# A change to a kernel

A Trainium2 kernel in Tile. Each change is traced through the code before it is run; then its result is given, and at the end why.

## The kernel

This version passes the check below. Parts that the changes do not touch are left out, as marked.

~~~python
from contextlib import ExitStack
import concourse.bass as bass
import concourse.tile as tile
from concourse import mybir
from concourse._compat import with_exitstack
F32 = mybir.dt.float32
I32 = mybir.dt.int32
U32 = mybir.dt.uint32
AF = mybir.ActivationFunctionType
ALU = mybir.AluOpType
AX = mybir.AxisListType
PSUM = bass.MemoryType.PSUM
B, D, C, NH, DH, KC = 4, 256, 1024, 16, 64, 4
HP = NH // 2
TC, TH, TE = 32, 16, 8
TP = 2 * TC
BL = 256
NE, NF = 8, 512
P = 128
RW = D + 8
TOK, DIF, FIRST, WHO = D, D + 1, D + 2, D + 4
CLIP = 5.0
SAFE = 4.99
SILU_MIN = -0.28
DOUBTS = 32
# ... lines 26 to 32 stand in the diff
    ("ident", P), ("iota8", NE), ("mask", HP * DH), ("sel", TH * P), ("zw", P + TH - 1), ("bones", 2),
):
    _C[_name] = (_at, _at + _w)
    _at += _w
C_COLS = _at
C_SHORT = P + NE
def apart(tc, later, earlier):
    tc.declare_no_dep(later.ins, earlier.ins, reason="rows of different tokens or places")
def behind(tc, later, *earlier):
    for one in earlier:
        tc.add_manual_dep(
            later.ins,
            one.ins.name,
            mybir.DependencyInfo(mybir.DependencyClass.Sync, mybir.DependencyReason.DATA),
            reason="rows written there",
        )
# ... lines 49 to 53 left out
def modulation(tc, a, modt, run, modc=None):
# ... lines 55 to 58 left out
    with tc.tile_pool(name="m_sb", bufs=1) as mp, tc.tile_pool(
# ... lines 60 to 111 left out
def layernorm(nc, modt, eps):
    def norm_mod(pool, x, shift, scale, name, eng=None):
# ... lines 114 to 116 left out
        mv = pool.tile([P, 2], F32, name=f"{name}_mv")
        nc.vector.bn_aggr(mv, st)
        rs = pool.tile([P, 1], F32, name=f"{name}_rs")
# ... lines 120 to 128 left out
def adaln_block(ctx: ExitStack, tc: tile.TileContext, a: dict, out: bass.AP):
    nc = tc.nc
    nch = a["x"].shape[0]
    x1_dram = nc.dram_tensor("x1_scratch", [nch, P, D], F32, kind="Internal").ap()
# ... lines 133 to 145 left out
    rt = Routes(nc, cst, nch, con, ones, modt)
    chunks(tc, a, nch, con, ones, modt, modc, x1_dram, rt, out)
    blocks(tc, a, nch, con, modt, rt, out)
    with tc.tile_pool(name="n_ps", bufs=1, space=PSUM) as pp:
        ps = pp.tile([1, 1], F32, name="ps_ok")
        nc.tensor.matmul(ps, lhsT=rt.ok[:, 0:1], rhs=ones[:, 0:1], start=True, stop=True)
# ... lines 152 to 156 left out
class Routes:
    def __init__(self, nc, pool, nch, con, ones, modt):
        self.room = nch * P + BL
        dram = lambda name, shape: nc.dram_tensor(name, shape, F32, kind="Internal").ap()
        self.rows = dram("rows_scratch", [NE * self.room + BL, RW])
        self.gates = dram("gates_scratch", [B, D])
        self.nb = 2 * nch * P // BL + NE - 1
        self.next = pool.tile([P, NE], F32, name="next")
        nc.vector.tensor_scalar(self.next, con["iota8"], float(self.room), None, ALU.mult)
        self.before = pool.tile([P, P], F32, name="before")
        nc.vector.tensor_tensor_scan(self.before, ones, con["ident"], 0.0, ALU.mult, ALU.add)
        nc.vector.tensor_tensor(self.before, self.before, con["ident"], ALU.subtract)
        self.zero = pool.tile([P, RW], F32, name="zero_row")
# ... lines 170 to 172 left out
        self.tok, at, self.mark, self.line = toks[:, 0:1], toks[:, 1:2], toks[0:1, 2:3], toks[:, 3:4]
# ... lines 174 to 186 left out
        self.of = pool.tile([P, self.nb], F32, name="of_all")
        self.pad = pool.tile([P, 2, self.nb], F32, name="pad_all")
        self.ok = pool.tile([P, 2], F32, name="ok")
        self.nc, self.pool, self.nch, self.iota8 = nc, pool, nch, con["iota8"]
        self.sent = []
# ... lines 192 to 197 left out
    def plan(self, room):
        nc, pool, nch, iota8 = self.nc, self.pool, self.nch, self.iota8
        NB = self.nb
        NJ = nch * P // BL
        OVER = 1.0 / BL
        at = 0
# ... lines 204 to 232 left out
        of = self.of
# ... lines 234 to 243 left out
        nc.vector.scalar_tensor_tensor(off, off, float(BL), base, op0=ALU.mult, op1=ALU.add)
# ... lines 245 to 252 left out
        row = small("row", NB)
        nc.vector.tensor_reduce(row, pick, AX.X, ALU.add)
        nc.vector.scalar_tensor_tensor(row, iota, float(BL), row, op0=ALU.mult, op1=ALU.add)
# ... lines 256 to 266 left out
    def pads(self):
        nc, of, iota8, pick, NB = self.nc, self.of, self.iota8, self.pick, self.nb
        nch, small = self.nch, self.small
        some = small("some", 2, NE)
        nc.vector.tensor_scalar(some, self.free, 0.0, float(-nch * P), ALU.max, ALU.add)
        for s in range(2):
            nc.vector.tensor_tensor(
                pick,
                of.unsqueeze(2).to_broadcast([P, NB, NE]),
                iota8.unsqueeze(1).to_broadcast([P, NB, NE]),
                ALU.is_equal,
            )
            nc.vector.tensor_tensor(
                pick, pick, some[:, s].unsqueeze(1).to_broadcast([P, NB, NE]), ALU.mult
# ... lines 281 to 283 left out
def chunks(ctx, tc, a, nch, con, ones, modt, modc, x1_dram, rt, out):
    nc = tc.nc
    GA, SB, CB = 0, 1, 2
    ident, iota8 = con["ident"], con["iota8"]
    npair = nch // 2
    wp = ctx.enter_context(tc.tile_pool(name="c_w", bufs=1))
    bp = ctx.enter_context(tc.tile_pool(name="c_buf", bufs=1))
# ... lines 291 to 299 stand in the diff
    def take(pool, shape, name, tag=None, bufs=1, **more):
        tag = tag or name
        assert is_open.get(tag, 0) < bufs, tag
        is_open[tag] = is_open.get(tag, 0) + 1
        if bufs > 1:
            more["bufs"] = bufs
        return pool.tile(shape, F32, name=name, tag=tag, **more)
    def close(*tags):
        for tag in tags:
            is_open[tag] -= 1
            assert is_open[tag] >= 0, tag
    def need(*what):
        assert done.issuperset(what), what
    banks = [0]
    def bank(shape, name):
        banks[0] += 1
        return ps_g.tile(shape, F32, name=name, tag="g")
    half_p = lambda p: slice(p * 64, p * 64 + 64)
    quads = [slice(b * 32, b * 32 + 32) for b in range(B)]
# ... lines 319 to 324 left out
    conv = weight("conv", (P, 3, HP, KC + 1), nc.sync)
# ... lines 326 to 328 left out
    for p in range(2):
        for x in range(2):
            nc.scalar.dma_start(
                w_o[half_p(p)].rearrange("q (h x) d -> q x h d", x=2)[:, x],
                a["w_o"][half_p(x), :, p],
            )
        nc.sync.dma_start(b_gt[half_p(p)], a["b_g"][0, p].rearrange("(h i) -> i h", i=DH))
    bias = wp.tile([1, 2, 2, 2, HP], F32, name="bias")
    for par in range(2):
# ... lines 338 to 343 stand in the diff
    nc.gpsimd.memset(eye, 0.0)
    nc.gpsimd.memset(eye[:, 0 :: TC + 1], 1.0)
    diag = lambda z: z.rearrange("p t s -> p (t s)")[:, 0 : TC * TC : TC + 1]
    zero = bp.tile([P, TC], F32, name="zero")
    nc.gpsimd.memset(zero, 0.0)
    root = bp.tile([P, TC], F32, name="root")
    nc.gpsimd.memset(root, -0.5)
    T_all = bp.tile([P, 4, TE * (TC + 1)], F32, name="T")
    nc.gpsimd.memset(T_all, 0.0)
    T = T_all.rearrange("p x y -> p (x y)")[:, : TC * TC].rearrange("p (s t) -> p s t", t=TC)
    T_blocks = T_all[:, :, : TE * TC].rearrange("p x (s t) -> p x s t", t=TC)
    T_diag = T_all.rearrange("p x y -> p (x y)")[:, : TC * TC : TC + 1]
    hT = [bp.tile([P, 2, 2, B, KC - 1 + TC], F32, name=f"hT{i}") for i in range(2)]
    nc.gpsimd.memset(hT[0][:, :, 0, :, : KC - 1], 0.0)
    def statistics(rows):
        n = len(rows)
        mv = take(s1, [P, n, 2], "mv", padded_shape=[P, 8, 2])
        for i, x in enumerate(rows):
            st = s1.tile([P, 6], F32, name="st")
            nc.vector.bn_stats(st, x)
# ... lines 364 to 373 stand in the diff
        if name == "ln2_h":
            h = rt.h[turn[0] % 2]
            turn[0] += 1
        else:
            h = take(s2, [P, D], name, bufs=2)
        nc.scalar.activation(h[:, :D], x, AF.Identity, scale=stat[0], bias=stat[1])
# ... lines 380 to 384 left out
    def routing(chunks, hs):
        for (c, _), line in zip(chunks, hs):
            h = line[:, :D]
            ps = bank([P, 2, P], "ps_h2")
# ... lines 389 to 411 left out
            one = take(s1, [P, 2, NE], "one")
            nc.vector.tensor_tensor(
                one,
                iota8.unsqueeze(1).to_broadcast([P, 2, NE]),
                idf.unsqueeze(2).to_broadcast([P, 2, NE]),
# ... lines 417 to 419 left out
            nc.vector.tensor_tensor(both, one[:, 0], one[:, 1], ALU.add)
# ... lines 421 to 426 left out
            nc.gpsimd.tensor_tensor(free, free, left, ALU.add)
            yield
            ps = bank([P, 2, NE], "ps_rk")
# ... lines 430 to 443 stand in the diff
            nc.vector.tensor_copy(at, to)
            yield
            for k in range(2):
                one = nc.gpsimd.indirect_dma_start(
                    out=rt.rows,
                    out_offset=bass.IndirectOffsetOnAxis(ap=at[:, k : k + 1], axis=0),
                    in_=line,
                    in_offset=None,
# ... lines 452 to 457 stand in the diff
                nc.gpsimd.memset(rt.mark, 0.0)
            yield
    x_of = {}
    def load_x(c):
        x_of[c] = take(s3, [P, D], "x", bufs=9)
        for there, here in by_batch(a["x"][c], x_of[c]):
            nc.sync.dma_start(here, there)
    def load_kq(hp):
        w = s3.tile([P, 2, 2, P], F32, name="w_kq")
        for x, i in ((KK, 0), (QC, 1)):
# ... lines 468 to 476 stand in the diff
    w_next, v_next = [], []
    by_p = lambda z: z.rearrange("q (p x h) t -> q p x h t", p=2, x=2)
    def project(w, h_t, x, hp, o):
        ps = bank([P, 2 * B, KC - 1 + TC], "ps_q")
        for dc in range(2):
            nc.tensor.matmul(
                ps.rearrange("p y t -> p (y t)"),
                lhsT=w[:, dc],
                rhs=h_t[:, dc].rearrange("p x b t -> p (x b t)"),
                start=(dc == 0),
                stop=(dc == 1),
# ... lines 488 to 499 stand in the diff
    def idle(n):
        for _ in range(n):
            yield
    class Pair:
        def __init__(self, g, x, newer, after):
            self.g, self.x, self.newer, self.after = g, x, newer, after
            self.h_t = hT[g % 2]
        def rows(self):
            xs, after = self.newer or [], self.after
            rows = xs + [x for _, x in after]
            self.old = []
            if rows:
                stat = statistics(rows)
# ... lines 513 to 521 left out
            hs = [normed(x, stat(i), "ln1_h") for i, x in enumerate(xs)]
# ... lines 523 to 535 left out
        def decays(self):
            h_t = self.h_t
            need(("h", self.g))
            ps = bank([P, 2, 2, 2, HP], "ps_ab")
            nc.tensor.matmul(
# ... lines 541 to 545 left out
                skip_group_check=True,
            )
            for par in range(2):
                for dc in range(2):
                    for b, q in enumerate(quads):
                        nc.tensor.matmul(
# ... lines 552 to 556 left out
                            skip_group_check=True,
# ... lines 558 to 584 left out
            self.a_t = take(s2, [P, 2, TC], "a_t", bufs=3)
# ... lines 586 to 591 left out
            done.add(("dec", self.g))
            yield
        def keys_and_queries(self):
            need(("h", self.g), ("halo", self.g))
            kq = self.kq = take(s2, [P, 2, HP, 2, B, TC], "kq", bufs=2)
# ... lines 597 to 605 stand in the diff
                        if i and hp == HP - 1:
                            done.add(("kq", self.g))
                        yield
        def values(self):
            need(("h", self.g), ("halo", self.g))
            self.v = []
# ... lines 612 to 622 stand in the diff
                        ps,
                        lhsT=wg[:, dc],
                        rhs=self.h_t[:, dc, :, :, KC - 1 :].rearrange("p x b t -> p (x b) t"),
# ... lines 626 to 628 left out
                nc.scalar.activation(
                    gate[:, hp].rearrange("p x b t -> p (x b t)"),
                    ps.rearrange("p y t -> p (y t)"),
                    AF.Silu,
                    bias=b_gt[:, hp : hp + 1],
# ... lines 634 to 642 stand in the diff
            kend = self.kend = []
            kmax = take(s1, [P, 32], "kmax")
            for par in range(2):
                kend.append(take(s3, [P, HP, 2, DH], "kend", bufs=3))
                for x in range(2):
                    need(("kq", self.g))
                    hs = slice(4 * x, 4 * x + 4)
                    ps = bank([P, 4, 2, DH], "ps_kt")
                    for i in range(4):
                        nc.tensor.transpose(
                            ps[:, i].rearrange("q p j -> q (p j)"),
                            self.kq[:, 0, 4 * x + i, par].rearrange("q b t -> q (b t)"),
                            ident,
                        )
                    pick = lambda z: z.rearrange("q (p x h) -> q x h p", p=2, x=2)[:, par, hs]
# ... lines 658 to 677 left out
        def triangle(self):
            g, kq, dec, gam = self.g, self.kq, self.dec, self.gam
            need(("kq", g), ("dec", g))
            kk_r = self.kk_r = take(s1, [P, 32, TC], "kk_r")
            dq = self.dq = take(s2, [P, 32, TC], "dq", bufs=2)
# ... lines 683 to 757 left out
            for x in range(2):
                at = [slice(x * TH + y * TE, x * TH + (y + 1) * TE) for y in range(2)]
# ... lines 760 to 786 left out
            Tt = self.Tt = take(s2, [P, 32, TC], "Tt", bufs=2)
# ... lines 788 to 802 left out
        def scaled(self):
            g, kq = self.g, self.kq
# ... lines 805 to 812 left out
            for w in (1, 0):
                for par in range(2):
# ... lines 815 to 824 left out
                    if w == 1:
                        last = take(s3, [P, B, HP], "last", bufs=3)
                        nc.gpsimd.tensor_copy(last.rearrange("q b h -> q h b"), sc[:, :, :, TC - 1])
                        self.last.append(last)
                    close(("kk", "kk_r")[par])
                    if (w, par) == (0, 1):
                        done.add(("scaled", g))
                    yield
        def below(self):
            need(("Tr", self.g))
            kd, Tn, Tr, Tt = self.kd, self.Tn, self.Tr, self.Tt
            ps = bank([P, 32, TH], "ps_t1")
            at = banks[0]
            for n in range(32):
                for q in quads:
# ... lines 840 to 846 stand in the diff
            yield
            ps = bank([P, 32, TH], "ps_t2")
            at = banks[0]
            for n in range(32):
                for q in quads:
                    nc.tensor.matmul(
                        ps[q.start : q.start + TH, n],
                        lhsT=low[q, n],
                        rhs=Tr[q, n],
                        start=True,
                        stop=True,
# ... lines 858 to 864 stand in the diff
                nc.scalar.copy(Tt[top, :, TH:], ps[top])
            done.add(("T", self.g))
            yield
# ... lines 868 to 872 left out
    def in_halves(o, z):
        for x in range(2):
            nc.gpsimd.tensor_copy(
                o[:, x].rearrange("q (h p y) -> q h p y", p=2, y=2),
                z.rearrange("q (p x h) -> q x h p", p=2, x=2)[:, x]
                .unsqueeze(3).to_broadcast([P, HP, 2, 2]),
            )
    def to_channels(g, hs):
        h_t = hT[g % 2]
        if g > 0:
            nc.gpsimd.tensor_copy(h_t[:, :, 0, :, : KC - 1], hT[1 - g % 2][:, :, 1, :, TC:])
        ps = bank([P, 2, 2, B, TC], "ps_h")
        for par, h in enumerate(hs):
# ... lines 886 to 890 left out
        for dc in range(2):
            for b in range(B):
                nc.scalar.activation(
                    h_t[:, dc, :, b, KC - 1 :],
                    ps[:, dc, :, b],
                    AF.Identity,
                    scale=modc[:, dc, 1, b : b + 1],
                    bias=modc[:, dc, 0, b : b + 1],
                )
        done.add(("h", g))
    def halo(g):
        h_t = hT[g % 2]
        nc.gpsimd.tensor_copy(h_t[:, :, 1, :, : KC - 1], h_t[:, :, 0, :, TC:])
        done.add(("halo", g))
# ... lines 905 to 1074 stand in the diff
            yield
            nc.gpsimd.tensor_tensor(x1, x1, add, ALU.add)
            close("Tr")
            nc.sync.dma_start(x1_dram[c], x1)
            finished.append((c, x1))
            yield
            nc.sync.dma_start(
# ... lines 1082 to 1089 stand in the diff
                apply_absolute_value=True,
            )
            for b, q in enumerate(quads):
                nc.sync.dma_start(
                    rt.u_dram[b][:, c * TC : (c + 1) * TC].rearrange("n t i -> t n i"),
                    u[q].rearrange("q h p (y i) -> q (h p y) i", y=2),
                )
            close("u")
            yield
            grow = take(s1, [P, 2, 32], "grow")
            nc.vector.tensor_tensor(
                grow,
                most.rearrange("q n z -> q z n"),
                self.pair.k_twice[:, par].unsqueeze(1).to_broadcast([P, 2, 32]),
                ALU.mult,
            )
            close("most")
            grow_t = take(s1, [P, 2, TC], "grow_t")
            nc.vector.transpose(
                grow_t.rearrange("q z t -> q (z t)"), grow.rearrange("q z n -> q (z n)")
            )
            close("grow")
            yield
            for z in range(2):
                at = c * TC
                nc.vector.tensor_tensor_scan(
                    rt.peak[:, z, at + 1 : at + 1 + TC], self.pair.a_t[:, par], grow_t[:, z],
                    rt.peak[:, z, at : at + 1], ALU.mult, ALU.add,
                )
            close("grow_t")
            if par == 1:
                close("a_t", "k_twice")
# ... lines 1122 to 1131 stand in the diff
            if name in streams:
                next(streams[name], None)
        for left in streams.values():
            for _ in left:
                pass
    def preparing(pair):
        return dict(
            n=pair.rows(),
            r=pair.routes(),
            d=pair.decays(),
            k=pair.keys_and_queries(),
            v=pair.values(),
            t=pair.triangle(),
            h=pair.rows_of_k(),
            s=pair.scaled(),
        )
    def sent(chunks, last):
        while True:
            if chunks:
                stat = statistics([x for _, x in chunks])
                yield
                hs = [normed(x, stat(i), "ln2_h") for i, (_, x) in enumerate(chunks)]
                close("rs", "nm")
                yield
                for h in hs:
                    modulated(h)
                yield
                yield from routing(chunks, hs)
                if chunks[-1][0] == last:
                    return
            while not finished:
                yield
            chunks = [finished.pop(0)]
    def loads(first):
        for c in range(first, min(first + 2, nch)):
            load_x(c)
            yield
# ... lines 1169 to 1181 stand in the diff
    )
# ... lines 1183 to 1189 stand in the diff
    close("rs", "nm")
    to_channels(0, hs)
    halo(0)
    newer = [x_of.pop(2 + par) for par in range(2)] if npair > 1 else None
    now = Pair(0, now_x, newer, [])
# ... lines 1195 to 1203 stand in the diff
            newer = [x_of.pop(2 * g + 4 + par) for par in range(2)] if g + 2 < npair else None
            now = Pair(g + 1, x, newer, after)
            streams.update(preparing(now))
            work(streams, PLAN)
        else:
            sending = sent(after, nch - 2)
            for i, name in enumerate(name for name in PLAN if name in streams):
                next(streams[name], None)
                if i % 2:
                    next(sending, None)
# ... lines 1214 to 1220 stand in the diff
    room = take(s2, [P, NH * 2 * TC * B], "plan", tag="kq", bufs=2)
    rt.plan(room)
    for _ in bounds:
        pass
    rt.pads()
    close("kq")
    ok = rt.ok
    ext = s1.tile([P, 2], F32, name="ext")
    nul = S.rearrange("p b h i -> p (b h i)")
    nc.scalar.activation(nul, nul, AF.Identity, scale=0.0, accum_out=ext[:, 1:2])
# ... lines 1231 to 1235 left out
def steps(ctx, tc, a, nch, ones, eps, x1_dram):
    nc = tc.nc
    SA, CA, GA = 0, 1, 2
    wp = ctx.enter_context(tc.tile_pool(name="a_w", bufs=1))
# ... lines 1240 to 1242 left out
    ident, mask, bones, zw = con["ident"], con["mask"], con["bones"], con["zw"]
# ... lines 1244 to 1247 left out
    bp = ctx.enter_context(tc.tile_pool(name="a_buf", bufs=1))
    sp = ctx.enter_context(tc.tile_pool(name="a_tmp", bufs=1))
# ... lines 1250 to 1252 left out
    ps_y = ctx.enter_context(tc.tile_pool(name="a_psy", bufs=1, space=PSUM))
    ps_k = ctx.enter_context(tc.tile_pool(name="a_psk", bufs=1, space=PSUM))
    ps_m = ctx.enter_context(tc.tile_pool(name="a_psm", bufs=2, space=PSUM))
# ... lines 1256 to 1270 left out
    S = [bp.tile([P, HP, DH], F32, name=f"S{b}") for b in range(B)]
    aS = [bp.tile([P, HP, DH], F32, name=f"aS{b}") for b in range(B)]
    ext = bp.tile([P, 3, HP, B, KC - 1 + TC], F32, name="ext")
    kq = [bp.tile([P, TH + half, P], F32, name=f"kq{half}") for half in range(2)]
# ... lines 1275 to 1284 left out
    def pre(i):
# ... lines 1286 to 1296 left out
        ps_s = ps_m.tile([P, 2 * NH], F32, name="ps_s", tag="m")
        nc.tensor.matmul(ps_s, lhsT=ones, rhs=b_ab, start=True, stop=False)
# ... lines 1299 to 1315 left out
        for hp in range(HP):
# ... lines 1317 to 1327 left out
            for w in range(3):
                taps = conv[:, w, hp]
# ... lines 1330 to 1353 left out
        for hp in range(HP):
# ... lines 1355 to 1365 left out
        ps_t = ps_m.tile([NH, 3, P], F32, name="ps_t", tag="m")
# ... lines 1367 to 1372 left out
        for hp in range(HP):
# ... lines 1374 to 1422 left out
        ps_g = ps_k.tile([P, HP * DH], F32, name="ps_g", tag="k")
# ... lines 1424 to 1438 left out
        ps_c = ps_k.tile([P, HP // 2, 2, 64], F32, name="ps_c", tag="k")
# ... lines 1440 to 1445 left out
        ps_o = ps_m.tile([P, D], F32, name="ps_o", tag="m")
# ... lines 1447 to 1455 left out
        x1 = sp.tile([P, D], F32, name="x1")
# ... lines 1457 to 1537 left out
class Doubts:
    def __init__(self, nc, pool, psum, nch, rt):
        self.nc, self.pool, self.psum, self.nch, self.rt = nc, pool, psum, nch, rt
    def parts(self):
        nc, nch, rt, peak = self.nc, self.nch, self.rt, self.rt.peak
        ok = rt.ok[:, 0:1]
        K = DOUBTS
# ... lines 1545 to 1548 left out
        reduce, both = nc.vector.tensor_reduce, nc.vector.tensor_tensor
# ... lines 1550 to 1556 left out
        rank = new(P, nch)
# ... lines 1558 to 1560 left out
        ps = self.psum.tile([P, D], F32, name="ps_yb")
# ... lines 1562 to 1592 left out
        part = new(P, K, nch)
# ... lines 1594 to 1606 left out
        ps = self.psum.tile([P, D], F32, name="ps_yb")
# ... lines 1608 to 1613 left out
        at = new(K, 2, dtype=U32)
# ... lines 1615 to 1633 left out
        yield from (None for _ in range(3))
# ... lines 1635 to 1671 left out
def blocks(ctx, tc, a, nch, con, modt, rt, out):
    nc = tc.nc
    GB = 3
    ident = con["ident"]
    NS = BL // P
    NB, table = rt.nb, rt.table
    kp = ctx.enter_context(tc.tile_pool(name="b_keep", side="right", bufs=1))
    sp = ctx.enter_context(tc.tile_pool(name="b_sb", side="right", bufs=2))
    wp = ctx.enter_context(tc.tile_pool(name="b_w", side="right", bufs=4))
    ps_t = ctx.enter_context(tc.tile_pool(name="b_pst", bufs=2, space=PSUM))
    ps_h = ctx.enter_context(tc.tile_pool(name="b_psh", bufs=4, space=PSUM))
    ps_y = ctx.enter_context(tc.tile_pool(name="b_psy", bufs=2, space=PSUM))
# ... lines 1684 to 1689 left out
    ctx.enter_context(tc.manual_schedule(engines={E.SP, E.PE, E.DVE, E.Activation}))
# ... lines 1691 to 1710 left out
            self.b2 = wp.tile([P, D], F32, name="b2")
# ... lines 1712 to 1715 left out
            ps = ps_t.tile([P, 2, NS, P], F32, name="ps_t")
# ... lines 1717 to 1748 left out
            self.gate = sp.tile([P, NS, D], F32, name="gate")
# ... lines 1750 to 1790 left out
    for one in todo[:3]:
# ... lines 1792 to 1798 left out
    for i, one in enumerate(todo):
# ... lines 1800 to 1807 left out
        now = []
# ... lines 1809 to 1818 left out
    for _ in checks:
        pass
@with_exitstack
def experts(ctx, tc, a, nch, con, norm_mod, modt, x1_dram, out):
    nc = tc.nc
    SB, CB, GB = 1, 2, 3
    ident, iota8 = con["ident"], con["iota8"]
    nsub = min(4, nch)
    wp = ctx.enter_context(tc.tile_pool(name="e_w", bufs=1))
    sp = ctx.enter_context(tc.tile_pool(name="e_sb", bufs=2))
    ps_h = ctx.enter_context(tc.tile_pool(name="e_psh", bufs=3, space=PSUM))
    ps_y = ctx.enter_context(tc.tile_pool(name="e_psy", bufs=3, space=PSUM))
    ps_m = ctx.enter_context(tc.tile_pool(name="e_psm", bufs=2, space=PSUM))
# ... lines 1832 to 1835 left out
    b2 = wp.tile([NE, D], F32, name="b2")
# ... lines 1837 to 1839 left out
        w1.append(wp.tile([P, 2, NF], F32, name=f"w1_{e}"))
        nc.scalar.dma_start(w1[e], a["w1"][e])
        w2.append(wp.tile([P, 4, D], F32, name=f"w2_{e}"))
        nc.scalar.dma_start(w2[e], a["w2"][e])
    for g in range(nch // nsub):
        x1 = sp.tile([P, nsub, D], F32, name="x1e", bufs=3)
# ... lines 1846 to 1873 left out
            one = sp.tile([P, 2, NE], F32, name="one")
# ... lines 1875 to 1947 left out
    nch = x.shape[1] // TC
# ... lines 1949 to 1991 left out
    nch = arrays["x"].shape[0]
# ... lines 1993 to 1998 left out
~~~

## The check

Each version is built for the chip and then run in the instruction-level simulator with its race detector on. The run must end, and the outputs must be finite and agree with the reference within bounds. A version can fail by a data race, a semaphore race, a deadlock, NaN or inf, wrong values, a read of memory that it has not written, or a refusal by the build. The simulator fills memory that was never written with NaN and refuses most reads of bytes that still belong to an earlier tile. Tile gives a tile its slot at its first write; tiles of one tag take their slots in the order in which the code first writes them, while other ready work may be reordered; a deadlock over slots is found when the kernel is built.

## Change 1, to the kernel above

~~~diff
--- before.py
+++ after.py
@@ -26,7 +26,7 @@
 LN_EPS = 1e-5
 NORM_EPS = 1e-12
 GATE_MIN = 0.25
-PLAN = "dkkllbdkllckcnkkllkdllckccnvcvbcbvcvcdkckcdncvccckkbrcckckckknvcrrckcccvkkxkcckckvrkckcttchtttrxtrrhcttrccvccrvthccchvsvhttbctsctccthcttctvtcvctnsccvvvccsrcrnttccsssvtcctsvscbtcrcv"
+PLAN = "llllllllllbbbffffccccccccccceeeeeeeeeeeffffbbbccccccccccceeeeeeeeeeennnnnnnnrrrrrrrrrrrrrrddddddddkkkkkkkkkkkkkkkkkkkkkkkkkkkkkkkkkkvvvvvvvvvvvvvvvvvvvvvvvvvvtttttttttttttttttttttttttttttthhhhhhhhssssssssssssxxxzzzzzzz"
 _C = {}
 _at = 0
 for _name, _w in (
@@ -291,9 +291,9 @@
     s1 = ctx.enter_context(tc.tile_pool(name="c_one", bufs=1))
     s2 = ctx.enter_context(tc.tile_pool(name="c_two", bufs=2))
     s3 = ctx.enter_context(tc.tile_pool(name="c_thr", bufs=3))
-    ps_c = ctx.enter_context(tc.tile_pool(name="c_psc", bufs=3, space=PSUM))
-    ps_s = ctx.enter_context(tc.tile_pool(name="c_pss", bufs=1, space=PSUM))
-    ps_g = ctx.enter_context(tc.tile_pool(name="c_psg", bufs=3, space=PSUM))
+    ps_c = ctx.enter_context(tc.tile_pool(name="c_psc", bufs=1, space=PSUM))
+    ps_s = ctx.enter_context(tc.tile_pool(name="c_pss", bufs=2, space=PSUM))
+    ps_g = ctx.enter_context(tc.tile_pool(name="c_psg", bufs=4, space=PSUM))
     E = mybir.EngineType
     ctx.enter_context(tc.manual_schedule(engines={E.PE, E.DVE, E.Activation, E.Pool}))
     is_open, done = {}, set()
@@ -338,6 +338,7 @@
         for s in range(2):
             nc.vector.tensor_copy(bias[:, s, :, par], b_ab[:, s])
     QC, KK, VC = 0, 1, 2
+    AS = 1
     S = bp.tile([P, B, HP, DH], F32, name="S")
     nc.gpsimd.memset(S, 0.0)
     eye = bp.tile([P, TH * (TC + 1) + 1], F32, name="eye")
@@ -364,10 +365,11 @@
             nc.vector.bn_aggr(mv[:, i], st)
         rs = take(s1, [P, n], "rs", padded_shape=[P, 8])
         nc.vector.tensor_scalar_add(rs, mv[:, :, 1], LN_EPS)
+        nm = take(s1, [P, n], "nm", padded_shape=[P, 8])
+        nc.vector.tensor_scalar(nm, mv[:, :, 0], -1.0, None, ALU.mult)
+        close("mv")
         nc.gpsimd.tensor_tensor(rs, rs, root[:, :n], ALU.pow)
-        nm = take(s1, [P, n], "nm", padded_shape=[P, 8])
-        nc.vector.scalar_tensor_tensor(nm, mv[:, :, 0], -1.0, rs, op0=ALU.mult, op1=ALU.mult)
-        close("mv")
+        nc.gpsimd.tensor_tensor(nm, nm, rs, ALU.mult)
         return lambda i: (rs[:, i : i + 1], nm[:, i : i + 1])
     turn = [0]
     def normed(x, stat, name):
@@ -430,14 +432,14 @@
             nc.tensor.matmul(ps[:, 0], lhsT=rt.before, rhs=both, start=True, stop=True)
             nc.tensor.matmul(ps[:, 1], lhsT=ones, rhs=both, start=True, stop=True)
             close("both")
-            rank = take(s1, [P, 2, NE], "rank")
-            nc.scalar.copy(rank, ps)
-            yield
-            row = s1.tile([P, NE], F32, name="row")
-            nc.vector.tensor_tensor(row, rank[:, 0], rt.next, ALU.add)
-            nc.vector.tensor_tensor(rt.next, rank[:, 1], rt.next, ALU.add)
-            close("rank")
-            nc.vector.tensor_tensor(one, one, row.unsqueeze(1).to_broadcast([P, 2, NE]), ALU.mult)
+            held = banks[0]
+            yield
+            assert banks[0] < held + 4
+            nc.vector.tensor_tensor(ps[:, 0], ps[:, 0], rt.next, ALU.add)
+            nc.vector.tensor_tensor(
+                one, one, ps[:, 0].unsqueeze(1).to_broadcast([P, 2, NE]), ALU.mult
+            )
+            nc.vector.tensor_tensor(rt.next, ps[:, 1], rt.next, ALU.add)
             nc.vector.tensor_reduce(to, one, AX.X, ALU.add)
             close("one")
             at = s2.tile([P, 2], U32, name="at")
@@ -452,6 +454,10 @@
                 )
                 for other in rt.sent:
                     apart(tc, one, other)
+                assert sum(n <= c for n, _ in blanks) == (c + 1) * NE
+                for n, other in blanks:
+                    if n > c:
+                        apart(tc, one, other)
                 if len(rt.sent) == 4:
                     behind(tc, one, rt.sent.pop(0))
                 rt.sent.append(one)
@@ -468,9 +474,9 @@
             nc.sync.dma_start(w[:, :, i], a["w_qkv"][:, :, x, hp])
         return w
     def load_v(hp):
-        w = s3.tile([P, 2, P], F32, name="w_v", bufs=2)
+        w = s3.tile([P, 2, P], F32, name="w_v", bufs=3)
         nc.sync.dma_start(w, a["w_qkv"][:, :, VC, hp])
-        wg = s3.tile([P, 2, P], F32, name="w_gt", bufs=2)
+        wg = s3.tile([P, 2, P], F32, name="w_gt", bufs=4)
         for p in range(2):
             nc.sync.dma_start(wg[:, :, half_p(p)], a["w_g"][:, :, p, hp * DH : (hp + 1) * DH])
         return w, wg
@@ -488,12 +494,16 @@
             )
         taps = conv[:, x, hp]
         o = o.rearrange("p x b t -> p (x b) t")
-        tap = lambda j: ps[:, :, j : j + TC]
-        nc.scalar.activation(o, tap(0), AF.Identity, scale=taps[:, 0:1], bias=taps[:, KC : KC + 1])
+        nc.scalar.activation(
+            o, ps[:, :, 0:TC], AF.Identity, scale=taps[:, 0:1], bias=taps[:, KC : KC + 1]
+        )
+        return ps, taps, o
+    def convolve(*projected):
         for j in range(1, KC):
-            nc.vector.scalar_tensor_tensor(
-                o, tap(j), taps[:, j : j + 1], o, op0=ALU.mult, op1=ALU.add
-            )
+            for ps, taps, o in projected:
+                nc.vector.scalar_tensor_tensor(
+                    o, ps[:, :, j : j + TC], taps[:, j : j + 1], o, op0=ALU.mult, op1=ALU.add
+                )
     def silu(f):
         f = f.rearrange("p h x b t -> p (h x b t)")
         nc.scalar.activation(f, f, AF.Silu)
@@ -597,9 +607,12 @@
             for hp in range(HP):
                 w = w_next.pop(0)
                 w_next.append(load_kq((hp + 2) % HP))
+                two = []
                 for x, i in ((KK, 0), (QC, 1)):
-                    project(w[:, :, i], self.h_t, x, hp, kq[:, i, hp])
+                    two.append(project(w[:, :, i], self.h_t, x, hp, kq[:, i, hp]))
                     yield
+                convolve(*two)
+                yield
                 if hp % 2:
                     for i in range(2):
                         silu(kq[:, i, hp - 1 : hp + 1])
@@ -612,11 +625,18 @@
             gate = self.gate = take(s2, [P, HP, 2, B, TC], "gate", bufs=2)
             for hp in range(HP):
                 if hp % 2 == 0:
-                    self.v.append(take(s2, [P, 2, 2, B, TC], "v", bufs=6))
-                w, wg = v_next.pop(0)
-                v_next.append(load_v((hp + 1) % HP))
-                project(w, self.h_t, VC, hp, self.v[-1][:, hp % 2])
-                yield
+                    two, wgs = [], []
+                    if hp % 4 == 0:
+                        self.v.append(take(s2, [P, 4, 2, B, TC], "v", bufs=3))
+                    for i in range(2):
+                        w, wg = v_next.pop(0)
+                        v_next.append(load_v((hp + i + 2) % HP))
+                        wgs.append(wg)
+                        two.append(project(w, self.h_t, VC, hp + i, self.v[-1][:, hp % 4 + i]))
+                        yield
+                    convolve(*two)
+                    yield
+                wg = wgs[hp % 2]
                 ps = bank([P, 2 * B, TC], "ps_gt")
                 for dc in range(2):
                     nc.tensor.matmul(
@@ -634,9 +654,9 @@
                 )
                 yield
                 if hp % 2:
-                    silu(self.v[-1])
-                    if hp == HP - 1:
-                        done.add(("v", self.g))
+                    silu(self.v[-1][:, hp % 4 - 1 : hp % 4 + 1])
+                    if hp % 4 == 3:
+                        done.add(("v", self.g, hp // 4))
                     yield
         def rows_of_k(self):
             need(("kq", self.g), ("dec", self.g))
@@ -840,7 +860,7 @@
                     nc.tensor.matmul(ps[q, n], lhsT=kd[q, n], rhs=Tn[q, n], start=True, stop=True)
                 if n % 8 == 7 and n < 31:
                     yield
-                    assert banks[0] < at + 3
+                    assert banks[0] < at + 4
             close("gam", "A")
             low = take(s1, [P, 32, TH], "low", tag="prod")
             nc.scalar.mul(low, ps, -1.0)
@@ -858,7 +878,7 @@
                     )
                 if n % 8 == 7 and n < 31:
                     yield
-                    assert banks[0] < at + 3
+                    assert banks[0] < at + 4
             close("prod", "Tr")
             for q in quads:
                 top = slice(q.start, q.start + TH)
@@ -905,170 +925,157 @@
     class Chunk:
         def __init__(self, pair, par):
             self.pair, self.par, self.c = pair, par, 2 * pair.g + par
-        def passes(self, prev):
+            self.u, self.yT, self.ended = [], [], []
+        def passes(self, x):
             pair, par, g = self.pair, self.par, self.pair.g
-            kq, v, Tt, dq, kend = pair.kq, pair.v, pair.Tt, pair.dq, pair.kend[par]
+            kq, Tt, dq, kend = pair.kq, pair.Tt, pair.dq, pair.kend[par]
+            hs = slice(4 * x, 4 * x + 4)
+            heads = range(4 * x, 4 * x + 4)
             n_of = lambda p, hp: p * 16 + par * 8 + hp
-            yield from prev.outputs() if prev else idle(2)
-            need(("v", g), ("scaled", g), ("kt", g))
-            ps_z = [ps_c.tile([P, HP, DH], F32, name="ps_z", tag="c") for _ in range(2)]
-            for hp in range(HP):
+            need(("scaled", g), ("kt", g))
+            ps = take(ps_c, [P, 4, B, 2, TC], "ps_S")
+            for hp in heads:
+                for b in range(B):
+                    for p in range(2):
+                        nc.tensor.matmul(
+                            ps[half_p(p), hp % 4, b],
+                            lhsT=S[half_p(p), b, hp],
+                            rhs=kq[half_p(p), :, hp, par, b],
+                            start=(hp % 2 == 0 and b == 0),
+                            stop=False,
+                            skip_group_check=True,
+                        )
+                if hp % 2:
+                    yield
+            if par == 1 and self.second("kq"):
+                close("kq")
+            need(("v", g, x))
+            z = take(s1, [P, 4, B, TC], "z")
+            nc.vector.tensor_tensor(
+                z.rearrange("q h b t -> q (h b) t"),
+                ps.rearrange("q h b i t -> q (h b) i t")[:, :, 0],
+                pair.v[x][:, :, par],
+                ALU.add,
+            )
+            if par == 1:
+                close("v")
+            yield
+            aS = self.decayed(x)
+            yield
+            ps_t = bank([P, 4, P], "ps_z")
+            for i in range(4):
+                nc.tensor.transpose(ps_t[:, i], z[:, i].rearrange("q b t -> q (b t)"), ident)
+            close("z")
+            zr = take(s1, [P, 4, 2, DH], "zr")
+            nc.scalar.copy(zr.rearrange("q h p i -> q h (p i)"), ps_t)
+            yield
+            need(("T", g))
+            if not self.u:
+                self.u.append(take(s1, [P, HP, 2, DH], "u", bufs=2))
+            u = self.u[0]
+            ps_u = bank([P, 4, 2, DH], "ps_u")
+            at = banks[0]
+            for hp in heads:
                 for p in range(2):
-                    nc.tensor.matmul(
-                        ps_z[p][:, hp],
-                        lhsT=v[hp // 2][half_p(p), hp % 2, par].rearrange("q b t -> q (b t)"),
-                        rhs=ident[half_p(p), half_p(p)],
-                        start=(hp == 0),
-                        stop=False,
-                        skip_group_check=True,
-                    )
-                if hp == HP // 2 - 1:
+                    for q in quads:
+                        nc.tensor.matmul(
+                            ps_u[q, hp % 4, p],
+                            lhsT=Tt[q, n_of(p, hp)],
+                            rhs=zr[q, hp % 4, p],
+                            start=True,
+                            stop=True,
+                        )
+                if hp % 4 == 1:
                     yield
-            if par == 1:
-                close("v", "v", "v", "v")
-            yield
-            z = take(s1, [P, 2, HP, DH], "z", tag="o")
-            for hp in range(HP):
+                    assert banks[0] < at + 4
+            nc.scalar.copy(u[:, hs], ps_u)
+            close("zr")
+            done.add(("u", self.c, x))
+            if par == 1 and self.second("Tt"):
+                close("Tt")
+            yield
+            for hp in heads:
                 for p in range(2):
                     for b, q in enumerate(quads):
                         nc.tensor.matmul(
-                            ps_z[p][q, hp],
-                            lhsT=kq[half_p(p), 0, hp, par, b],
-                            rhs=S[half_p(p), b, hp],
+                            ps[half_p(p), hp % 4, b, 1],
+                            lhsT=u[q, hp, p],
+                            rhs=dq[q, n_of(p, hp)],
                             start=False,
                             stop=True,
                             skip_group_check=True,
                         )
-                if hp % 2 and hp < HP - 1:
+                if hp % 4 == 1:
                     yield
-            for p in range(2):
-                nc.scalar.copy(z[:, p], ps_z[p])
-            yield
-            aS = self.decayed(0)
-            yield
-            need(("T", g))
-            u = self.u = take(s1, [P, HP, 2, DH], "u", bufs=2)
-            for p in range(2):
-                ps = ps_c.tile([P, HP, DH], F32, name="ps_u", tag="c")
-                for hp in range(HP):
-                    for q in quads:
-                        nc.tensor.matmul(
-                            ps[q, hp], lhsT=Tt[q, n_of(p, hp)], rhs=z[q, p, hp], start=True, stop=True
-                        )
-                    if hp == HP // 2 - 1:
-                        yield
-                nc.scalar.copy(u[:, :, p], ps)
-                if p == 0:
-                    yield
-            close("o")
+            if not self.yT:
+                self.yT.append(take(s1, [P, HP, B, TC], "yT"))
+            nc.vector.tensor_tensor(
+                self.yT[0][:, hs].rearrange("q h b t -> q (h b) t"),
+                ps.rearrange("q h b i t -> q (h b) i t")[:, :, 1],
+                pair.gate[:, hs, par].rearrange("q h b t -> q h (b t)"),
+                ALU.mult,
+            )
+            close("ps_S")
+            done.add(("y", self.c, x))
             if par == 1:
-                close("Tt")
-            yield
-            yield from prev.finish() if prev else idle(3)
-            ps_o = [ps_c.tile([P, HP, DH], F32, name="ps_o", tag="c") for _ in range(2)]
-            for hp in range(HP):
-                for p in range(2):
-                    for b, q in enumerate(quads):
-                        nc.tensor.matmul(
-                            ps_o[p][q, hp],
-                            lhsT=kq[half_p(p), 1, hp, par, b],
-                            rhs=S[half_p(p), b, hp],
-                            start=(hp == 0),
-                            stop=False,
-                            skip_group_check=True,
-                        )
-                if hp % 2 and hp < HP - 1:
-                    yield
-            if par == 1:
-                close("kq")
-            yield
-            def state(b2):
-                ps = ps_s.tile([P, 2, HP, DH], F32, name="ps_s")
-                for hp in range(HP):
+                if self.second("dq"):
+                    close("dq")
+                if self.second("gate"):
+                    close("gate")
+            yield
+            for b2 in range(2):
+                bs = slice(2 * b2, 2 * b2 + 2)
+                ps = ps_s.tile([P, 2, 4, DH], F32, name="ps_s")
+                for hp in heads:
                     for i in range(2):
+                        q = quads[2 * b2 + i]
                         for p in range(2):
-                            q = quads[2 * b2 + i]
                             nc.tensor.matmul(
-                                ps[half_p(p), i, hp],
+                                ps[half_p(p), i, hp % 4],
                                 lhsT=kend[q, hp, p],
                                 rhs=u[q, hp, p],
                                 start=True,
                                 stop=True,
                             )
-                    if hp == HP // 2 - 1:
-                        yield
-                nc.vector.tensor_tensor(S[:, 2 * b2 : 2 * b2 + 2], ps, aS, ALU.add)
-                close("aS")
-            yield from state(0)
-            yield
-            aS = self.decayed(1)
-            close("last")
-            yield
-            o = self.o = take(s1, [P, HP, 2, DH], "o")
-            for p in range(2):
-                for hp in range(HP):
-                    for q in quads:
-                        nc.tensor.matmul(
-                            ps_o[p][q, hp],
-                            lhsT=dq[q, n_of(p, hp)],
-                            rhs=u[q, hp, p],
-                            start=False,
-                            stop=True,
-                            skip_group_check=True,
-                        )
-                    if hp == HP // 2 - 1:
-                        yield
-                nc.scalar.copy(o[:, :, p], ps_o[p])
-                if p == 0:
+                nc.vector.tensor_tensor(S[:, bs, hs], ps, aS[:, bs], ALU.add)
+                if b2 == 0:
                     yield
-            if par == 1:
-                close("dq")
-            yield
-            yield from state(1)
-            close("kend")
-            yield
-        def decayed(self, b2):
-            bs = slice(2 * b2, 2 * b2 + 2)
-            aS = take(s1, [P, 2, HP, DH], "aS")
+            close("aS")
+            if self.second("kend"):
+                close("kend")
+            yield
+        def second(self, what):
+            self.ended.append(what)
+            return self.ended.count(what) == 2
+        def decayed(self, x):
+            hs = slice(4 * x, 4 * x + 4)
+            aS = take(s1, [P, B, 4, DH], "aS", bufs=AS)
             nc.gpsimd.tensor_tensor(
-                aS.rearrange("q b h i -> q (b h) i"),
-                S[:, bs].rearrange("q b h i -> q (b h) i"),
-                self.pair.last[self.par][:, bs].rearrange("q b h -> q (b h)").unsqueeze(2)
-                .to_broadcast([P, 2 * HP, DH]),
+                aS,
+                S[:, :, hs],
+                self.pair.last[self.par][:, :, hs].unsqueeze(3).to_broadcast([P, B, 4, DH]),
                 ALU.mult,
             )
+            if self.second("last"):
+                close("last")
             return aS
-        def outputs(self):
-            yT = self.yT = take(s1, [P, HP, B, TC], "yT")
-            for x in range(2):
-                hs = slice(4 * x, 4 * x + 4)
-                ps = bank([P, 4, B, TC], "ps_y")
-                for i in range(4):
-                    nc.tensor.transpose(
-                        ps[:, i].rearrange("q b t -> q (b t)"),
-                        self.o[:, 4 * x + i].rearrange("q p i -> q (p i)"),
-                        ident,
-                    )
-                nc.vector.tensor_tensor(yT[:, hs], ps, self.pair.gate[:, hs, self.par], ALU.mult)
-                if x == 0:
-                    yield
-            close("o")
-            if self.par == 1:
-                close("gate")
-            yield
         def finish(self):
-            c, x1 = self.c, self.pair.x[self.par]
+            c, x1, yT = self.c, self.pair.x[self.par], self.yT[0]
             ps_w = bank([P, D], "ps_w")
+            at = banks[0]
             for hp in range(HP):
+                if hp % 4 == 0:
+                    need(("y", c, hp // 4))
                 nc.tensor.matmul(
                     ps_w,
-                    lhsT=self.yT[:, hp].rearrange("q b t -> q (b t)"),
+                    lhsT=yT[:, hp].rearrange("q b t -> q (b t)"),
                     rhs=w_o[:, hp],
                     start=(hp == 0),
                     stop=(hp == HP - 1),
                 )
                 if hp == HP // 2 - 1:
                     yield
+                    assert banks[0] < at + 4
             close("yT")
             add = take(s1, [P, D], "add", tag="Tr", padded_shape=[P, 2 * D])
             nc.vector.tensor_tensor(add, ps_w, modt[:, GA], ALU.mult)
@@ -1082,8 +1089,10 @@
                 out[c].rearrange("(h b t) d -> b h (t d)", h=2, b=B),
                 x1_dram[c].rearrange("(b h t) d -> b h (t d)", h=2, b=B),
             )
+            yield
         def bounds(self):
-            c, par, u = self.c, self.par, self.u
+            need(("u", self.c, 0), ("u", self.c, 1))
+            c, par, u = self.c, self.par, self.u[0]
             most = take(s1, [P, 32, 2], "most")
             nc.vector.tensor_reduce(
                 most, u.rearrange("q h p (n i) -> q (h p n) i", n=4), AX.X, ALU.max,
@@ -1122,10 +1131,18 @@
             yield
     g_dram = nc.dram_tensor("g_scratch", [npair, 2, 32, B, TC], F32, kind="Internal").ap()
     rows = rt.rows[: NE * rt.room].rearrange("(e n p) d -> n p e d", e=NE, p=P)
-    blank = iter(range(nch + BL // P))
+    blank = iter([(n, e) for n in range(nch + BL // P) for e in range(NE)])
+    blanks = []
     def clear(count):
-        for _, n in zip(range(count), blank):
-            nc.sync.dma_start(rows[n], rt.zero.unsqueeze(1).to_broadcast([P, NE, RW]))
+        for _, (n, e) in zip(range(count), blank):
+            one = nc.sync.dma_start(rows[n][:, e], rt.zero)
+            for other in rt.sent:
+                apart(tc, one, other)
+            blanks.append((n, one))
+    def clears():
+        for _ in range(6):
+            clear(3)
+            yield
     finished = []
     def work(streams, plan):
         for name in plan:
@@ -1169,13 +1186,16 @@
     def both_of(pair, prev):
         chunks = [Chunk(pair, par) for par in range(2)]
         one = [prev] + chunks[:1]
-        def passes():
-            for c, before in zip(chunks, one):
-                yield from c.passes(before)
+        def passes(x):
+            for c in chunks:
+                yield from c.passes(x)
+        def finishes():
+            for before in one:
+                yield from before.finish() if before else idle(4)
         def bounds():
             for before in one:
                 yield from before.bounds() if before else idle(3)
-        return chunks[-1], passes(), bounds()
+        return chunks[-1], dict(c=passes(0), e=passes(1), f=finishes(), b=bounds())
     nc.sync.dma_start(
         rt.rows[NE * rt.room :].rearrange("(s p) d -> p s d", p=P),
         rt.zero.unsqueeze(1).to_broadcast([P, BL // P, RW]),
@@ -1183,7 +1203,7 @@
     for c in range(min(6, nch)):
         load_x(c)
     w_next += [load_kq(0), load_kq(1)]
-    v_next.append(load_v(0))
+    v_next += [load_v(0), load_v(1)]
     now_x = [x_of.pop(par) for par in range(2)]
     stat = statistics(now_x)
     hs = [normed(x, stat(i), "ln1_h") for i, x in enumerate(now_x)]
@@ -1195,9 +1215,8 @@
     work(preparing(now), PLAN)
     prev = None
     for g in range(npair):
-        clear(3)
-        prev, passes, bounds = both_of(now, prev)
-        streams = dict(l=now.below(), c=passes, b=bounds, x=loads(2 * g + 6))
+        prev, streams = both_of(now, prev)
+        streams.update(l=now.below(), x=loads(2 * g + 6), z=clears())
         after, finished[:] = list(finished), []
         if g + 1 < npair:
             x = newer
@@ -1214,7 +1233,7 @@
             work(streams, "")
     bounds = prev.bounds()
     next(bounds)
-    for part in (prev.outputs(), prev.finish(), sending, sent([], nch - 1)):
+    for part in (prev.finish(), sending, sent([], nch - 1)):
         for i, _ in enumerate(part):
             if i % 2:
                 next(bounds, None)
~~~

### Trace

1. The hunks in order.
- `PLAN`: streams grouped in blocks; new letters `f`, `e`, `z`.
- PSUM pools: `c_psc` 3→1, `c_pss` 1→2, `c_psg` 3→4. `AS = 1`.
- `statistics`: `nm` is negated on VectorE and multiplied by `rs` on GpSimd.
- `routing`: `rank` and `row` go; VectorE reads and writes `ps_rk` in PSUM. New `blanks` assert and `apart` calls.
- `load_v`: `w_v` 3 slots, `w_gt` 4.
- `project` returns `ps`; `convolve` runs the taps after a yield. `v` becomes [P,4,2,B,TC], 3 slots.
- Asserts on `banks[0]` use +4.
- - `passes(x)`: rewritten per half of the heads; new `ps_S` and `zr`; `z`, `ps_z`, `ps_u` reshaped; `outputs` removed; `finish` becomes stream `f`.
- `clear`: one DMA per (n, e), run as stream `z`. `v_next` starts with two loads.

2. PSUM space. `ps_S` is 4·4·2·32 = 1024 fp32, 2 banks. `ps_s` is 2·4·64 = 512 fp32, 1 bank, times 2. `ps_g` is 4 slots of 1 bank (`ps_z`, `ps_u` are 512 fp32 each). Total 8, as before (3+2+3).

3. Does the plan fit the generators? `passes(x)` yields 2+1+1+1+1+1+1+1+1+1 = 11 times per chunk. The plan has 10 `c`, 11 `e`, later 10 `c`, 11 `e`. Counting `fcccccccccce`: "ccccccccccc" must be resolved, since 10 would leave `close("aS")` unrun and `take` with `AS = 1` would assert. The string `ffffccccccccccceeeeeeeeeeeffff` holds 11 `c` and 11 `e`, and the second run the same. So each chunk half ends at its last yield. `ps_S`, `z`, `zr`, `aS` are closed before `e` takes them.

4. `finish` yields 4 times, matching `ffff` and `idle(4)`. The second `ffff` finishes chunk 0 after both halves set `("y", c, 0/1)`. `yT` has one slot: `prev.finish` closes it before chunk 0 takes it, and chunk 0's finish closes it before chunk 1. `u` has 2 slots: `bbb` closes prev's `u` at its first step; chunk 0 takes one; the second `bbb` closes it. `need("T")` is met by the `l` block (4+4 yields within 10).

5. Tag `v`, 3 slots: pair g's two tiles close in chunk par 1 of `c` and `e`, before the `v` block opens two more. `kq`, `Tt`, `dq`, `gate` close on the second half through `second`. `k` needs 8·3+4·2 = 32 yields, `v` needs 4·(3+2+1) = 24; both blocks are at least that long. `wgs` holds two `wg` while two more load: 4 slots. `w` has one in use and two ahead: 3 slots. Two `ps_q` are held across yields inside an unbroken block, with 4 slots in tag `g`.

6. The `blanks` assert. There are 18 clears per trip, 8 per row block n. Routing in trip g handles `after`, finished in trip g−1: chunks 2g−3 and 2g−2. It needs 8(2g−1) clears and has 18g. In the last trip `sending` runs to chunk nch−2, needing 8(nch−1) with 18(npair−1) = 9nch−18 done before `z`; that holds for nch ≥ 10. `nch` is set by the input shape, which is not printed. `apart(one, other)` for n > c holds because chunk c adds at most 128 rows per expert, so rows stay below (c+1)·128.

7. Written-bits of `ps_S`. Shape [P,4,B,2,TC]: each head takes 256 columns, so heads 0,1 lie in bank 0 and 2,3 in bank 1. `start=(hp % 2 == 0 and b == 0)` fires for both p, on partitions 0–63 and 64–127, disjoint quadrants. Later matmuls find cleared bits and overwrite. The second group `ps[half_p(p), hp % 4, b, 1]` with `start=False` adds to set bits. This is the idiom in the Trainium skill, "PSUM — Partial Sum Buffer". The VectorE read in between leaves the bits alone.

8. Row tiles in the first `ps_S` group. p=0 reads partitions 0–63 and writes partitions 0–63; p=1 reads and writes 64–127. The row tiles differ, but so do the output quadrants. `ps_u[q, ...]` with `Tt[q]`, `zr[q]` likewise keeps each row tile in its own quadrant.

9. Row tiles in the second `ps_S` group. For hp=0, p=0 the inner loop `for b, q in enumerate(quads)` issues four matmuls back to back: `lhsT=u[q, hp, p]`, `rhs=dq[q, n_of(p, hp)]`, with q at partitions 0, 32, 64, 96. These are four row tiles of K=32. All four write `ps[half_p(0), 0, b, 1]`: partitions 0–63, columns b·64+32 to b·64+63, all in bank 0, quadrants 0 and 1. Is anything ordering them? They carry only queue order. The Trainium skill, "TensorE: Matmul & The Clock Gate", states that matmuls in distinct row groups run concurrently, starting about 4 ns apart. The PSUM page states that two row tiles of one tiling mode writing one bank × quadrant raise `PSUM_COLLISION`. `skip_group_check=True` adds no wait, and no instruction stands between them. The old code wrote `ps_o[p][q, hp]`, where each row tile had its own quadrant. This is a bank conflict, met in chunk 0, first half.

10. The state update, compared. `ps_s` [P,2,4,DH] is now one bank. i=0 and i=1 use `quads[2*b2+i]`, different row tiles, and both write `ps[half_p(p), i, hp % 4]` on the same partitions. The old tile was [P,2,HP,DH], 512 fp32 per i, so each i, and so each row tile, had its own bank. That layout shows the passing code kept row tiles apart by bank; the change removes the separation. It is a second conflict of the same kind, after step 9.

11. Operands. Each VectorE op takes at most one PSUM tensor input (`ps[:, 0]` with `rt.next`, `one` with `ps[:, 0]`, `ps` with `aS`). PSUM writes are fp32. GpSimd touches `nm`, `rs`, `S`, `aS`, all SBUF. `pair.v[x][:, :, par]` is [P,4,B,TC] against a [P,16,32] output, and `gate` is [P,4,128] against [P,16,32]: equal element counts of 512, with differing dims. Whether the builder accepts that is not shown by the printed lines.

12. Values. `S^T k` gives [i, t] per head and batch, matching `v` in channel layout; the transpose gives `zr` [(b t), (p i)]. `u^T dq` gives [i, t], the transpose of the old `dq^T u`. The halves touch disjoint `S[:, :, hs]`, and `S` is written only after its reads. In `routing`, `ps[:, 0]` adds `rt.next` before `rt.next` is updated, as before.

13. Weighing. Space, slots, asserts and written-bits close on the printed lines, given nch ≥ 10. A build refusal over operand shapes or over row tiles sharing a bank is possible but not shown. The conflict of step 9 is present on every schedule and is met first at run time, with step 10 behind it. The forecast is a PSUM bank conflict reported as a data race.

Verdict before the run: it fails with a data race (chance of passing: 17 in 100).

### Result

The version failed with a data race.

~~~text
PsumBankConflict: PSUM bank conflict (core 0): PE WRITE(ps_S_1210) and the earlier PE WRITE(ps_S_1210) both use PSUM bank 0, partitions 0-31, and nothing orders them: the earlier instruction is PE instruction #570 and engine PE is only synchronized with PE instructions through #569. PSUM collision: two Tensor Engine matmuls from different row tiles (stationary operands at SBUF partitions 0 and 32, tiling mode 32x64) write the same PSUM bank quadrant (partitions 0-63 and 0-63) without ordering. The PE array runs different row tiles of one tiling mode concurrently; on trn2 this is NRT error 1004 (PSUM_COLLISION) at 4 or more fp32 columns per matmul and silently wrong sums at 1-2 columns.
Prior Instruction I-1289 :  PE Matmult wait:S[Activation_49]>=81 out=[dt.float32@ps_S_1210_set+32:[[1024, 64], [1, 32]]] in=[dt.float32@dq_673_set:[[1024, 32], [1, 32]], dt.float32@u_1254_set:[[1024, 32], [1, 64]]] start_tensor_calc=False stop_tensor_calc=True tile_size=(32, 64) tile_position=(0, 0) 
Current Instruction I-1290 :  PE Matmult out=[dt.float32@ps_S_1210_set+96:[[1024, 64], [1, 32]]] in=[dt.float32@dq_673_set+32768:[[1024, 32], [1, 32]], dt.float32@u_1254_set+32768:[[1024, 32], [1, 64]]] start_tensor_calc=False stop_tensor_calc=True tile_size=(32, 64) tile_position=(32, 0) 
~~~

## Trying a fix

Step 9 found it: bank 0 of `ps_S_1210`, partitions 0-31, is written by row tiles at partitions 0 and 32, columns 32 and 96, without a wait. Step 10's `ps_s` shares the slip. Each bank needs one row tile until VectorE has read it.

~~~diff
--- before.py
+++ after.py
@@ -934,13 +934,14 @@
             n_of = lambda p, hp: p * 16 + par * 8 + hp
             need(("scaled", g), ("kt", g))
-            ps = take(ps_c, [P, 4, B, 2, TC], "ps_S")
+            ps = take(ps_c, [P, 2, 4, 2, 2, TC], "ps_S")
+            of_two = lambda d, i: ps[:, :, :, d, i].rearrange("q c h t -> q h c t")
             for hp in heads:
                 for b in range(B):
                     for p in range(2):
                         nc.tensor.matmul(
-                            ps[half_p(p), hp % 4, b],
+                            ps[half_p(p), b % 2, hp % 4, b // 2],
                             lhsT=S[half_p(p), b, hp],
                             rhs=kq[half_p(p), :, hp, par, b],
-                            start=(hp % 2 == 0 and b == 0),
+                            start=(hp % 4 == 0 and b < 2),
                             stop=False,
                             skip_group_check=True,
@@ -952,10 +953,9 @@
             need(("v", g, x))
             z = take(s1, [P, 4, B, TC], "z")
-            nc.vector.tensor_tensor(
-                z.rearrange("q h b t -> q (h b) t"),
-                ps.rearrange("q h b i t -> q (h b) i t")[:, :, 0],
-                pair.v[x][:, :, par],
-                ALU.add,
-            )
+            for d in range(2):
+                bs = slice(2 * d, 2 * d + 2)
+                nc.vector.tensor_tensor(
+                    z[:, :, bs], of_two(d, 0), pair.v[x][:, :, par, bs], ALU.add
+                )
             if par == 1:
                 close("v")
@@ -995,25 +995,25 @@
                 close("Tt")
             yield
-            for hp in heads:
-                for p in range(2):
-                    for b, q in enumerate(quads):
-                        nc.tensor.matmul(
-                            ps[half_p(p), hp % 4, b, 1],
-                            lhsT=u[q, hp, p],
-                            rhs=dq[q, n_of(p, hp)],
-                            start=False,
-                            stop=True,
-                            skip_group_check=True,
-                        )
-                if hp % 4 == 1:
-                    yield
             if not self.yT:
                 self.yT.append(take(s1, [P, HP, B, TC], "yT"))
-            nc.vector.tensor_tensor(
-                self.yT[0][:, hs].rearrange("q h b t -> q (h b) t"),
-                ps.rearrange("q h b i t -> q (h b) i t")[:, :, 1],
-                pair.gate[:, hs, par].rearrange("q h b t -> q h (b t)"),
-                ALU.mult,
-            )
+            for d in range(2):
+                bs = slice(2 * d, 2 * d + 2)
+                for hp in heads:
+                    for p in range(2):
+                        for b in range(2 * d, 2 * d + 2):
+                            q = quads[b]
+                            nc.tensor.matmul(
+                                ps[half_p(p), b % 2, hp % 4, d, 1],
+                                lhsT=u[q, hp, p],
+                                rhs=dq[q, n_of(p, hp)],
+                                start=False,
+                                stop=True,
+                                skip_group_check=True,
+                            )
+                nc.vector.tensor_tensor(
+                    self.yT[0][:, hs, bs], of_two(d, 1), pair.gate[:, hs, par, bs], ALU.mult
+                )
+                if d == 0:
+                    yield
             close("ps_S")
             done.add(("y", self.c, x))
@@ -1024,20 +1024,17 @@
                     close("gate")
             yield
-            for b2 in range(2):
-                bs = slice(2 * b2, 2 * b2 + 2)
-                ps = ps_s.tile([P, 2, 4, DH], F32, name="ps_s")
+            for b, q in enumerate(quads):
+                ps = ps_s.tile([P, 4, DH], F32, name="ps_s")
                 for hp in heads:
-                    for i in range(2):
-                        q = quads[2 * b2 + i]
-                        for p in range(2):
-                            nc.tensor.matmul(
-                                ps[half_p(p), i, hp % 4],
-                                lhsT=kend[q, hp, p],
-                                rhs=u[q, hp, p],
-                                start=True,
-                                stop=True,
-                            )
-                nc.vector.tensor_tensor(S[:, bs, hs], ps, aS[:, bs], ALU.add)
-                if b2 == 0:
+                    for p in range(2):
+                        nc.tensor.matmul(
+                            ps[half_p(p), hp % 4],
+                            lhsT=kend[q, hp, p],
+                            rhs=u[q, hp, p],
+                            start=True,
+                            stop=True,
+                        )
+                nc.vector.tensor_tensor(S[:, b, hs], ps, aS[:, b], ALU.add)
+                if b == 1:
                     yield
             close("aS")
~~~

Even batches use bank 0 of `ps_S`, odd ones bank 1; the `yT` read of batches 0 and 1 stands before the matmuls of 2 and 3. Each `ps_s` tile serves one batch, and its slot returns only after VectorE's read. PSUM stays at 8 banks and `passes` at 11 yields. The risks are the three free dims of the new VectorE operands, the wait between disjoint columns of one bank, and a fault hidden behind this one. Chance of passing: 73 in 100.

The patched version passed the check.

The run confirms that nothing in the check now objects to the order, slots or values, and that three free dims build; the chip was not tried. The patch cures the fault in `ps_S`; `ps_s` was never seen failing, so its hunk is not proven alone. "Each bank needs one row tile" is false: the `S` matmuls put both values of `p` into a bank, in separate quadrants. Given up in the second group of `ps_S` is the overlap of batches 0 and 1 with 2 and 3.

## Why change 1 failed

The rule is in the message and in the Trainium skill, "PSUM — Partial Sum Buffer": different row tiles of one tiling mode may not write one bank × quadrant unordered. Before the change `ps_o[p][q, hp]` gave each row tile its own quadrant, and `ps_s` gave each `i` its own bank. A run of the failing version on the chip would fail too: at 32 columns per matmul both sources give error 1004.

The trace in hindsight. Step 9 decided it. Step 3 is false in "The plan has 10 `c`, 11 `e`, later 10 `c`": each run holds 11 `c`, as the same step then recounts. Step 10's second conflict in `ps_s` was not reached; the patched version does not have it, since each batch gets a tile of its own; the two slots are reused, and a later batch's matmuls wait for VectorE's read of the tile that held the slot before. The first run settles step 11's doubt: the build accepted the differing dims. It also settles step 6, which rested on the unprinted `nch`: the `blanks` assert held at build. The values of step 12 were not compared in the failing version, since the run stopped at the conflict; in the patched version they agreed with the reference.

To carry over. When a change moves a matmul's output off the partitions of its operands or repacks a PSUM tile, work out bank and quadrant for each pair of matmuls, neighbours or not, whose `lhsT` starts at different 32-partition offsets and between which nothing waits. Two of one tiling mode that share a bank and quadrant need separate banks, separate quadrants, one row tile, or a wait or an explicit drain between them.
